# Gated state recurrence, then grouped top-four expert feed-forward with a shared expert

A Trainium2 kernel in raw Bass, and a series of changes to it. Each change is traced through the code, then its result is given.

Five engine blocks run side by side and are ordered only by explicit semaphores. A first phase walks 32 pairs of 128-token tiles: tokens are normalised and transposed, the gated recurrence and the shared feed-forward are computed with fp32r operands split into a high and a low part, and, one group of four tiles at a time, each token is routed to four of 32 experts. Gpsimd scatters the routed rows by indirect DMA from four rotating `rows` slots into `slot_rows`. A second phase loops over the experts with the two weight buffers of `w_hl`, taking 256 rows at a time through `up` and `down`, and gpsimd adds the results into `y_dram`, holding on `y_ready` and `added`. A closing loop over 32 chunks loads `y_dram`, applies `Silu` into rotating PSUM banks and stores the output.

## The inputs

The reference program's inputs, by name, type and shape:

~~~text
L0_attn_x: float32 [4, 2048, 256]
L0_attn_W_in: float32 [256, 264]
L0_attn_b_in: float32 [264]
L0_attn_W_g: float32 [264, 8]
L0_attn_b_g: float32 [8]
L0_attn_W_out: float32 [264, 256]
L0_attn_b_out: float32 [256]
L0_ffn_wg: float32 [32, 256]
L0_ffn_w1: float32 [32, 256, 256]
L0_ffn_w2: float32 [32, 256, 256]
L0_ffn_w3: float32 [32, 256, 256]
L0_ffn_sw1: float32 [256, 256]
L0_ffn_sw2: float32 [256, 256]
L0_ffn_sw3: float32 [256, 256]
~~~

## The kernel

This version passes the check below. Parts that the changes do not touch are left out, as marked.

~~~python
import concourse.bass as bass
from concourse import mybir
from contextlib import ExitStack
F32 = mybir.dt.float32
F32R = mybir.dt.float32r
BF16 = mybir.dt.bfloat16
I32 = mybir.dt.int32
U32 = mybir.dt.uint32
ALU = mybir.AluOpType
ACT = mybir.ActivationFunctionType
X = mybir.AxisListType.X
P = 128
D = 256
KD = D // P
B, S = 4, 2048
N = B * S
TILES = N // P
GT = 4
GN = GT * P
GROUPS = N // GN
SD = 8
E = 32
EG = 8
KEEP_GROUPS = 4
K = 4
CAP = int(1.25 * N * K / E)
PAIR = 2 * P
PAIRS = CAP // PAIR - 1
STRIDE = CAP + PAIR
LOGIT_ROW = 64
GATE_COLS = LOGIT_ROW + E
NORM_CHUNKS = ((0,), (1,), (2, 3), (4, 5, 6, 7), (8, 9, 10, 11), (12, 13, 14, 15))
ROW = D + 1 + E
TOK = D
WCOL = D + 1
FAR = 65536.0
CHUNK = 2
CHUNKS = TILES // CHUNK
SLOTS = 4
POOL_ADDS = range(13, CHUNKS - 1, 2)
A_PAIRS = N // PAIR
EPS_LN = 1e-5
EPS_W = 1e-9
MARKER = -8.0
MARK = 8.0
SCATTERS = 16 * GT * K
ALL_SCATTERED = 16 + SCATTERS * (GROUPS // SLOTS)
AHEAD = 2
EARLY = 3
FIRST_SPLITS = (23, 25, 27)
PREFILLS = EARLY * STRIDE // PAIR
NORM_STEPS = 4
ROUTE_STEPS = 32
def build(nc, x, w_in, b_in, w_g, b_g, w_out, b_out, wg, w1, w2, w3, sw1, sw2, sw3, out):
    ctx = ExitStack()
    with ctx:
        def sb(name, shape, dt=F32):
            return ctx.enter_context(nc.sbuf_tensor(name, shape, dt))
        def bank(name):
            return ctx.enter_context(nc.psum_tensor(name, [P, 512], F32))
        def sem(name):
            return ctx.enter_context(nc.semaphore(name))
        slot_rows = nc.dram_tensor("slot_rows", (E * STRIDE, ROW), F32).ap()
        y_dram = nc.dram_tensor("y_sum", (N, D), F32).ap()
# ... lines 65 to 74 left out
        acth = sb("acth", [P, KD * PAIR], F32R)
        actl = sb("actl", [P, KD * PAIR], F32R)
        yw = sb("yw", [P, 2, D])
        ident = sb("ident", [P, P])
        before = sb("before", [P, P], BF16)
        ones = sb("ones", [P, P], BF16)
        first_row = sb("first_row", [1, E], BF16)
        first_row_f = sb("first_row_f", [P, E])
        row_limit = sb("row_limit", [P, E])
        landed = sb("landed", [1, EARLY * AHEAD * SLOTS], I32)
        token = sb("token", [P, TILES])
        gate_bias = sb("gate_bias", [SD, 1])
        b_in_state = sb("b_in_state", [SD, 1])
        stats = sb("stats", [P, GT, 6])
        mean_var = sb("mean_var", [P, SLOTS * GT, 2])
        sd = sb("sd", [P, SLOTS * GT])
        rstd = sb("rstd", [P, SLOTS * GT])
        shift = sb("shift", [P, SLOTS * GT])
        logits = sb("logits", [P, GT, E])
# ... lines 94 to 112 left out
        with ExitStack() as first_phase:
            def sb_first(name, shape, dt=F32R):
                return first_phase.enter_context(nc.sbuf_tensor(name, shape, dt))
# ... lines 116 to 118 left out
            wgl = sb_first("wgl", [P, KD, GATE_COLS])
            logits_t = sb_first("logits_t", [E, PAIR], F32)
            wo = sb_first("wo", [P, D])
            state_hl = sb_first("state_hl", [P, GN])
        y_more = [sb(f"y_more{n}", [P, 2 * D]) for n in range(PAIRS)]
        meta = sb("meta", [P, 4, 2, 1 + E])
        flags = sb("flags", [1, E], I32)
        n_zeros = sb("n_zeros", [1, E], I32)
        n_rows = sb("n_rows", [1, E], I32)
        y_idx = sb("y_idx", [P, PAIRS + 1, 2], U32)
        gate, omg, states = raw[0:SD, 0, 0:PAIR], raw[0:SD, 1, 0:PAIR], raw[0:SD, 2, :]
        norm_scratch = [raw[:, 0, PAIR + n * SLOTS * GT:PAIR + (n + 1) * SLOTS * GT] for n in range(3)]
        sel = raw[:, 0, 2 * PAIR - GT * E:].rearrange("p (t e) -> p t e", t=GT)
        dest = raw[:, 1, PAIR:PAIR + GT * E].rearrange("p (t e) -> p t e", t=GT)
        counts, n_zeros_f, n_tmp = (logits[:, n, :] for n in range(3))
        seen_early = first_row_f[:, :].bitcast(BF16)[:, 0:GROUPS * EARLY].rearrange("p (g e) -> p g e", g=GROUPS)
        needed = raw[0:1, 0, PAIR:PAIR + EARLY * AHEAD * GROUPS]
        needed_sum = raw[0:1, 0, PAIR + EARLY * AHEAD * GROUPS:PAIR + EARLY * AHEAD * (GROUPS + SLOTS)]
        has_fifth = seen_new[0:1, :].bitcast(I32)
        flags_f = logits[0:1, 3, :]
        zero_rows = rows[1][:, 0:2, :]
        row_in = [rows[0][:, 2:4, :], rows[1][:, 2:4, :], rows[2][:, 0:2, :], rows[0][:, 0:2, :], rows[2][:, 2:4, :]]
        y_flat = [yw[:, :, :].rearrange("p t c -> p (t c)")] + [t[:, :] for t in y_more]
        y_out = [flat.rearrange("p (t c) -> p t c", t=2) for flat in y_flat]
        scratch = s_all[:, :, :].rearrange("p t c -> p (t c)")
        at = [0]
        def carve(parts, n):
            at[0] += n
            return scratch[0:parts, at[0] - n:at[0]]
        s_win = carve(P, KD * (D + SD)).rearrange("p (k c) -> p k c", k=KD)
        s_wout = carve(P, KD * D).rearrange("p (k c) -> p k c", k=KD)
        s_wout8 = carve(SD, D)
        s_wg = carve(P, KD * SD).rearrange("p (k c) -> p k c", k=KD)
        s_wg8 = carve(SD, SD)
# ... lines 153 to 155 left out
        s_bout = carve(1, D)
        s_wint = carve(P, KD * D).rearrange("p (k c) -> p k c", k=KD)
        s_wint8 = carve(SD, D)
        s_one = carve(1, 1)
        bias_low = carve(1, D)
        s_norm = [carve(P, SLOTS * GT) for _ in range(3)]
        xt, pb = bank("xt"), bank("pb")
        h1, h3, yb, gb = bank("h1"), bank("h3"), bank("yb"), bank("gb")
        ls = [bank("ls0"), bank("ls1")]
        banks = [xt, pb, h1, h3, yb, gb] + ls
        def bank_tiles(c):
            return banks[c % len(banks)][:, :].rearrange("p (t c) -> p t c", t=CHUNK)
        pos = pb[:, 0:GT * E].rearrange("p (t e) -> p t e", t=GT)
        cnt, cnt_early = pb[:, 0:E], pb[0:1, 0:EARLY * (GROUPS - 1)]
        x_loaded = [sem(f"x_loaded{n}") for n in range(SLOTS)]
        win_loaded = sem("win_loaded")
        wr_loaded = sem("wr_loaded")
        setup_loaded = sem("setup_loaded")
        small_loaded = sem("small_loaded")
# ... lines 175 to 199 left out
        h1_ready = sem("h1_ready")
        h3_ready = sem("h3_ready")
        silu_ready = sem("silu_ready")
        act_ready = sem("act_ready")
        acth_ready = sem("acth_ready")
        actl_ready = sem("actl_ready")
        down_ready = sem("down_ready")
        z_ready = sem("z_ready")
        z_stored = sem("z_stored")
        lt_ready = sem("lt_ready")
        lg_ready = sem("lg_ready")
        lg_taken = sem("lg_taken")
        ls_ready = sem("ls_ready")
        ls_taken = sem("ls_taken")
        route_step = sem("route_step")
        centred = sem("centred")
        exp_ready = sem("exp_ready")
        chosen_ready = sem("chosen_ready")
        pos_ready = sem("pos_ready")
# ... lines 219 to 244 left out
        LOADS = 12
        def weight_view(w):
            return w.rearrange("(k p) n -> p k n", p=P)
        def raw_view(n):
            return raw[:, n, :].rearrange("p (k n) -> p k n", k=KD)
        def first_raw(n):
            return s_all[:, TILES - 6 + 2 * n:TILES - 4 + 2 * n, :]
# ... lines 252 to 259 left out
        def tail_tokens(c):
            return slice(CHUNK * P * c, CHUNK * P * (c + 1))
        def tail_tiles(c):
            return slice(CHUNK * c, CHUNK * (c + 1))
        def y_buf(c):
            flat, part = y_homes[c]
            return flat[:, part * CHUNK * D:(part + 1) * CHUNK * D].rearrange("p (t c) -> p t c", t=CHUNK)
        def is_zero(v):
            return isinstance(v, int) and v <= 0
        def norm_chunk(g):
            return next(n for n, groups in enumerate(NORM_CHUNKS) if g in groups)
        def norm_cols(chunk):
            groups = NORM_CHUNKS[chunk]
            return slice(groups[0] % SLOTS * GT, (groups[-1] % SLOTS + 1) * GT)
        def norm_column(g):
            return g % SLOTS * GT
        def region(i):
            return slice(i * PAIR, i * PAIR + PAIR)
        def expert_loop(eng, section):
            with eng.Fori(0, E // 2 - 2) as i:
                section(i * 2 + 2, 0)
                section(i * 2 + 3, 1)
            section(E - 2, 0)
            section(E - 1, 1)
        def next_fills(e, slot):
            return e + (1, 1, -1, 2)[slot]
        def adds_done(e, slot):
            return 32 * e - 32 * (slot > 0)
        def fifth_adds(fifths):
            return 32 * fifths + 32
        def adds_before(e, slot):
            return adds_done(e - (slot == 0), slot)
        class PairCounter:
# ... lines 293 to 308 left out
            def flag_behind(self, e):
                return self.eng.snap(self.behind[e])
            def next_flag(self):
                self.eng.reg_alu(self.flag, self.flags, 1, ALU.bitwise_and)
                self.eng.reg_alu(self.flags, self.flags, 1, ALU.logical_shift_right)
                return self.eng.snap(self.flag)
            def now(self):
                return self.eng.snap(self.pairs)
            def fifths_now(self):
                return self.eng.snap(self.fifths)
            def next(self, slot):
                self.eng.reg_add(self.pairs, self.pairs, 1)
                if slot == PAIRS:
                    self.eng.reg_add(self.fifths, self.fifths, 1)
        def slots(eng, count, body):
            for slot in range(PAIRS):
                body(slot)
            with eng.If(count.next_flag() > 0):
                body(PAIRS)
        @block.sync
        def _(sp):
# ... lines 330 to 353 left out
            def store_z(q):
                sp.wait_ge(z_ready, 2 * q + 2)
                sp.dma_start(y_dram[bass.ds(q * PAIR, PAIR), :].rearrange("(t p) c -> p t c", p=P),
                             yw[:, :, :]).then_inc(z_stored, 16)
            with sp.Fori(0, A_PAIRS - 2) as q:
                store_z(q)
            def load_raw(e, n, expert=None):
                expert = e if expert is None else expert
                sp.wait_ge(wh_ready, 3 * e + 1 + n)
                sp.wait_ge(wl_ready, 3 * e + 1 + n)
                sp.dma_start(raw_view(n), (w1, w3, w2)[n][bass.ds(expert, 1), :, :]
                             .rearrange("a (k p) n -> p (a k) n", p=P)).then_inc(raw_loaded[n], 16)
# ... lines 366 to 380 left out
            def rows_landed(e, j):
                first = (e * AHEAD + max(j - 1, 0)) * SLOTS
                return [sp.value_load(landed[0:1, first + n:first + n + 1], min_val=16 + SCATTERS * (n == 0),
                                      max_val=ALL_SCATTERED) for n in range(SLOTS)]
            def ask_rows(e, j, buf):
                sp.dma_start(row_in[buf], slot_rows[bass.ds(e * STRIDE + j * PAIR, PAIR), :]
                             .rearrange("(t p) c -> p t c", p=P)).then_inc(row_loaded[buf], 16)
# ... lines 388 to 403 left out
            def is_fifth(e):
                return sp.value_load(has_fifth[0:1, bass.ds(e, 1)], min_val=0, max_val=1)
            def section(e):
                fifth = is_fifth(e)
                with sp.If(fifth > 0):
                    load_rows(e, PAIRS, PAIRS - 1)
                    load_rows(e + 1, 0, PAIRS, zeros_too=True)
                with sp.If(fifth < 1):
                    load_rows(e + 1, 0, PAIRS - 1, zeros_too=True)
                for n in range(3):
                    if isinstance(e, int) and e == E - 2:
                        load_raw(e + 2, n, 0)
                    else:
                        load_raw(e + 2, n)
                        if n == 0:
                            store_zeros(e + 2)
                    load_rows(e + 1, n + 1, n)
# ... lines 421 to 428 left out
            sp.wait_ge(state_high2, A_PAIRS)
            sp.wait_ge(dispatch_ready, GROUPS)
            for n in range(3):
                load_raw(1, n)
# ... lines 433 to 481 left out
            for c in range(CHUNKS):
                if c in POOL_ADDS:
                    sp.wait_ge(out_ready_pool, POOL_ADDS.index(c) + 1)
                else:
                    sp.wait_ge(out_ready, sum(n not in POOL_ADDS for n in range(c + 1)))
                sp.dma_start(out_flat[tail_tokens(c), :].rearrange("(t p) c -> p t c", p=P),
                             s_all[:, tail_tiles(c), :]).then_inc(out_stored, 16)
            sp.wait_ge(out_stored, 16 * CHUNKS)
        @block.gpsimd
        def _(pool):
            pool.memset(ident[:, :], 0.0).then_inc(consts_ready, 1)
            pool.memset(before[:, :], 0.0).then_inc(consts_ready, 1)
            pool.memset(ones[:, :], 1.0).then_inc(consts_ready, 1)
            pool.iota(first_row_f[:, :], [[STRIDE, E]], 0, 0, allow_small_or_imprecise_dtypes=True).then_inc(consts_ready, 1)
            pool.iota(row_limit[:, :], [[STRIDE, E]], CAP, 0, allow_small_or_imprecise_dtypes=True).then_inc(consts_ready, 1)
            pool.iota(token[:, :], [[P, TILES]], 0, 1, allow_small_or_imprecise_dtypes=True).then_inc(consts_ready, 1)
            pool.wait_ge(consts_ready, 6)
            pool.affine_select(out=ident[:, :], in_=ident[:, :], compare_op=ALU.not_equal, fill=1.0, base=0,
                               pattern=[[-1, P]], channel_multiplier=1).then_inc(consts_ready, 1)
            pool.affine_select(out=before[:, :], in_=before[:, :], compare_op=ALU.is_ge, fill=1.0, base=0,
                               pattern=[[-1, P]], channel_multiplier=1).then_inc(consts_ready, 1)
            pool.memset(zero_rows[:, :, 0:TOK], 0.0).then_inc(consts_ready, 1)
            pool.memset(zero_rows[:, :, WCOL:ROW], 0.0).then_inc(consts_ready, 1)
            pool.wait_ge(consts_ready, 10)
            pool.memset(zero_rows[:, :, TOK:TOK + 1], FAR).then_inc(zero_ready, 1)
            slot_bound = pool.to_reg(E * STRIDE - 1)
            token_bound = pool.to_reg(N - 1)
            def hold(sm, value):
                pool.wait_ge(sm, value)
                pool.sem_inc(held, 1)
            for n in range(SLOTS):
                pool.dma_start(primer[0:1, :], wg[n:n + 1, 0:1]).then_inc(scattered[n], 16)
                pool.wait_ge(scattered[n], 16)
            pool.wait_ge(prefilled, 16 * PREFILLS)
            count = PairCounter(pool, "pool")
            def add_pair(buf, fifth=False):
                p = count.now()
                for t in range(2):
                    hold(y_ready, 2 * p + t + 3)
                    pool.indirect_dma_start(
                        y_dram, bass.IndirectOffsetOnAxis(y_idx[:, buf, t:t + 1], 0), y_out[buf][:, t, :], None,
                        bounds_check=token_bound, oob_is_err=False, compute_op=ALU.add).then_inc(added[buf], 16)
                count.next(PAIRS if fifth else 0)
            for g in range(GROUPS):
                slot = g % SLOTS
                hold(dispatch_ready, g + 1)
                for t in range(GT):
                    if t == 1:
                        hold(actl_ready, 2 * (2 * g + 2))
                    elif t == 2 and g < GROUPS - 1:
                        hold(h3_ready, 2 * g + 3)
                    elif t == 3 and g < GROUPS - 1:
                        hold(actl_ready, 2 * (2 * g + 3))
                    elif t == 3:
                        pool.wait_ge(z_stored, 16 * A_PAIRS)
                        add_pair(0)
                    for k in range(K):
                        pool.indirect_dma_start(
                            slot_rows, bass.IndirectOffsetOnAxis(dest_idx[slot][:, t, k:k + 1], 0),
                            rows[slot][:, t, :], None, bounds_check=slot_bound, oob_is_err=False
                        ).then_inc(scattered[slot], 16)
            def all_added(e):
                for slot in range(PAIRS):
                    pool.wait_ge(added[slot], adds_done(e, slot))
                pool.wait_ge(added[PAIRS], fifth_adds(count.fifths_now()))
            def section(e, w_slot):
                def body(slot):
                    add_pair(slot, slot == PAIRS)
                    if slot == 0:
                        all_added(e)
                slots(pool, count, body)
            add_pair(1)
            add_pair(2)
            for n in range(EARLY):
                pool.wait_ge(added[n], 32)
            add_pair(3)
            add_pair(PAIRS)
            pool.wait_ge(counts_ready, 3)
            count.load_flags()
            expert_loop(pool, section)
            fifth_of_0, fifth_of_1 = count.flag_behind(0), count.flag_behind(1)
            add_pair(0)
            all_added(E)
            pool.sem_inc(held, 1)
            with pool.If(fifth_of_0 > 0):
                add_pair(PAIRS, True)
            add_pair(1)
            pool.wait_ge(added[1], adds_done(E + 1, 1))
            hold(added[PAIRS], fifth_adds(count.fifths_now()))
            with pool.If(fifth_of_1 > 0):
                add_pair(PAIRS, True)
            add_pair(2)
            pool.wait_ge(added[2], adds_done(E + 1, 2))
            pool.wait_ge(added[PAIRS], fifth_adds(count.fifths_now()))
            pool.sem_inc(held, 1)
            hold(xh_ready, count.now() + (A_PAIRS + 1))
            hold(xl_ready, count.now() + (A_PAIRS + 1))
            for c in range(CHUNKS):
                pool.dma_start(y_buf(c), y_dram[tail_tokens(c), :].rearrange("(t p) c -> p t c", p=P)
                               ).then_inc(y_loaded[c], 16)
            for c in POOL_ADDS:
                pool.wait_ge(gated, c + 1)
                nc.gpsimd.tensor_tensor(s_all[:, tail_tiles(c), :], s_all[:, tail_tiles(c), :],
                                        x_all[:, tail_tiles(c), :], ALU.add).then_inc(out_ready_pool, 1)
        @block.tensor
        def _(pe):
            mm = nc.tensor.matmul
            pe.wait_ge(win_loaded, 16)
            pe.wait_ge(consts_ready, 8)
            for j in range(KD):
                for k in range(KD):
                    nc.tensor.transpose(xt[:, j * D + k * P:j * D + k * P + P], s_win[:, k, j * P:j * P + P], ident[:, :])
            for k in range(KD):
                last = nc.tensor.transpose(pb[0:SD, k * P:k * P + P], s_win[:, k, D:D + SD], ident[:, :])
            last.then_inc(setup_pe, 1)
            pe.wait_ge(wr_loaded, 16)
            for k in range(KD):
                last = nc.tensor.transpose(h1[:, k * E:k * E + E], s_wr[:, k * P:k * P + P], ident[0:E, 0:E])
            last.then_inc(setup_pe, 1)
            pe.wait_ge(setup_loaded, 32)
            pe.wait_ge(small_loaded, 96)
            pe.wait_ge(dve_consts, DVE_CONSTS)
            pe.wait_ge(setup_act, 1)
            pe.wait_ge(setup_dve, 1)
# ... lines 606 to 616 left out
            for j in range(KD):
                mm(ls[0][0:1, 0:D], s_bin[:, j:j + 1], s_wout[:, j, :], start=(j == 0), stop=False)
            mm(ls[0][0:1, 0:D], s_one, s_bout, start=False, stop=True).then_inc(setup_pe, 1)
            def transposes(rows_t):
                for k in range(KD):
# ... lines 622 to 624 left out
                last.then_inc(xt_ready, 1)
            def up(p, wts, cols, between=None):
                pe.wait_ge(xh_ready, p + 1)
                pe.wait_ge(xl_ready, p + 1)
                for n, (dst, taken, made) in enumerate(((h1, silu_ready, h1_ready), (h3, act_ready, h3_ready))):
                    if not is_zero(p):
                        pe.wait_ge(taken, p)
                    for m in range(KD):
                        for k in range(KD):
                            out = dst[:, m * PAIR:m * PAIR + PAIR]
                            high = wts[:, 2 * n, k, m * P:m * P + P]
                            low = wts[:, 2 * n + 1, k, m * P:m * P + P]
                            mm(out, high, xh[:, k, cols], start=(k == 0), stop=False)
                            mm(out, low, xh[:, k, cols], start=False, stop=False)
                            ins = mm(out, high, xl[:, k, cols], start=False, stop=(k == KD - 1))
                    ins.then_inc(made, 1)
                    if n == 0 and between is not None:
                        between()
            def down(p, wts, taken):
                for sm, v in taken:
                    if not is_zero(v):
                        pe.wait_ge(sm, v)
                pe.wait_ge(acth_ready, 2 * p + 2)
                pe.wait_ge(actl_ready, 2 * p + 2)
                for t in range(2):
# ... lines 650 to 679 left out
            def add_states(p, i):
                pe.wait_ge(state_high2, p + 1)
                pe.wait_ge(state_low, p + 1)
                for t in range(2):
                    cols = slice(i * PAIR + t * P, i * PAIR + t * P + P)
                    mm(ls[t][:, 0:D], state_hl[:, cols], wo[:, :], start=False, stop=True).then_inc(ls_ready, 1)
            def transpose_tokens(p):
                pe.wait_ge(xn_ready, 2 * p + 2)
                if p > 0:
                    pe.wait_ge(xh_ready, p)
                    pe.wait_ge(xl_ready, p)
                    pe.wait_ge(lg_taken, p)
                transposes(rows[p // 2 % SLOTS][:, p % 2 * 2:p % 2 * 2 + 2, :])
            def gate_inputs(p):
# ... lines 694 to 706 left out
            def logit_transposes(p):
                pe.wait_ge(lt_ready, p + 1)
                for t in range(2):
                    last = nc.tensor.transpose(xt[:, t * E:t * E + E], logits_t[:, t * P:t * P + P], ident[0:E, 0:E])
                last.then_inc(lg_ready, 1)
# ... lines 712 to 716 left out
            logit_transposes(0)
            pe.wait_ge(wh_ready, 3)
            pe.wait_ge(wl_ready, 3)
            for p in range(A_PAIRS):
                g, i = divmod(p, 2)
# ... lines 722 to 727 left out
                def meanwhile():
# ... lines 729 to 734 left out
                    if p == A_PAIRS - 2:
                        pe.wait_ge(seen_ready, GROUPS)
                        pe.wait_ge(pos_taken, GROUPS - 1)
                        mm(cnt_early, ones[:, 0:1], seen_early[:, 1:GROUPS, :].rearrange("p g e -> p (g e)"),
                           start=True, stop=True).then_inc(cnt_ready, 1)
                    if p == A_PAIRS - 1:
                        pe.wait_ge(counts_ready, 1)
# ... lines 742 to 747 left out
            def look_ahead(q, buf, fills):
                pe.wait_ge(row_loaded[buf], fills * 16)
                pe.wait_ge(xh_ready, q + A_PAIRS)
                pe.wait_ge(xl_ready, q + A_PAIRS)
                transposes(row_in[buf])
            def down_before(q, wts):
                down(q + (A_PAIRS - 1), wts, [(y_ready, q * 2)])
            look_ahead(0, PAIRS - 1, 1)
            down(A_PAIRS - 1, w_hl[1], [(z_ready, 2 * A_PAIRS - 2)])
            pe.wait_ge(seen_ready, GROUPS + 1)
            pe.wait_ge(pos_taken, GROUPS)
            mm(cnt, ones[:, :], seen[:, :], start=True, stop=True).then_inc(cnt_ready, 1)
            def pair(w_slot, next_buf, next_fill, w_before):
                q = count.now()
                up(q + A_PAIRS, w_hl[w_slot], bass.ds((q % 2) * PAIR, PAIR),
                   lambda: look_ahead(q + 1, next_buf, next_fill))
                if w_before is not None:
                    down_before(q, w_hl[w_before])
            def splits_ready(e):
                pe.wait_ge(wh_ready, e * 3 + 6)
                pe.wait_ge(wl_ready, e * 3 + 6)
            def section(e, w_slot):
                def body(slot):
                    pair(w_slot, slot, count.fifths_now() + 1 if slot == PAIRS else next_fills(e, slot),
                         w_slot if slot > 0 else 1 - w_slot)
                    count.next(slot)
                splits_ready(e)
                slots(pe, count, body)
            def step(w_slot, next_buf, next_fill, w_before, slot=0):
                pair(w_slot, next_buf, next_fill, None if w_before is None else w_before)
                count.next(slot)
            splits_ready(0)
            step(0, 0, 1, None)
            pe.wait_ge(z_ready, 2 * A_PAIRS)
            step(0, 1, 1, 0)
            step(0, 3, 2, 0)
            splits_ready(1)
            step(1, 0, 2, 0)
            step(1, 1, 2, 1)
# ... lines 787 to 792 left out
            with pe.If(count.flag_behind(0) > 0):
                step(0, 1, next_fills(E, 1), 0, PAIRS)
            pe.wait_ge(wh_ready, (E + 1) * 3 + 5)
            pe.wait_ge(wl_ready, (E + 1) * 3 + 5)
            step(1, 2, next_fills(E, 2), 0)
            splits_ready(E + 1)
# ... lines 799 to 802 left out
        def _(sc):
            av = nc.scalar.activation
            n_setup = [0]
            def done(ins):
                n_setup[0] += 1
                ins.then_inc(setup_act, 1)
            sc.dma_start(s_wg, w_g[0:D, :].rearrange("(k p) c -> p k c", p=P)).then_inc(small_loaded, 16)
            sc.dma_start(s_wg8, w_g[D:D + SD, :]).then_inc(small_loaded, 16)
            sc.dma_start(s_bin, b_in[0:D].rearrange("(k p) -> p k", p=P),
                           allow_slow_non_contiguous=True).then_inc(small_loaded, 16)
            sc.dma_start(b_in_state[:, :], b_in[D:D + SD].rearrange("(p a) -> p a", a=1)).then_inc(small_loaded, 16)
            sc.dma_start(s_bg, b_g.rearrange("(p a) -> p a", a=1)).then_inc(small_loaded, 16)
            sc.dma_start(s_bout, b_out.rearrange("(a p) -> a p", a=1)).then_inc(small_loaded, 16)
            def norm_sd(chunk):
                sc.wait_ge(var_ready, chunk + 1)
                cols = norm_cols(chunk)
                av(sd[:, cols], sd[:, cols], ACT.Sqrt).then_inc(sd_ready, 1)
            def normalise(g, tiles):
# ... lines 821 to 826 left out
                for t in tiles:
                    c = norm_column(g) + t
                    av(rows[slot][:, t, 0:D], x_all[:, g * GT + t, :], ACT.Identity, bias=shift[:, c:c + 1],
                       scale=rstd[:, c:c + 1]).then_inc(xn_ready, 1)
            sc.wait_ge(dve_consts, 1)
            av(warm[:, :], s_one, ACT.Sqrt)
            norm_sd(0)
            sc.wait_ge(setup_pe, 1)
            done(av(s_wint, xt[:, :].rearrange("p (j c) -> p j c", j=KD), ACT.Copy))
            sc.wait_ge(dve_consts, DVE_CONSTS)
            normalise(0, range(2))
            sc.wait_ge(setup_pe, 2)
# ... lines 839 to 848 left out
            def split_high(wts, loads, matrices=range(3)):
                for n in matrices:
                    sc.wait_ge(raw_loaded[n], loads)
                    av(wts[:, 2 * n, :, :], raw_view(n), ACT.Copy).then_inc(wh_ready, 1)
            assert n_setup[0] == SETUP_ACT
            def exps(g):
                sc.wait_ge(centred, g + 1)
                av(ex[:, :, :], ex[:, :, :], ACT.Exp).then_inc(exp_ready, 1)
            def take_s(p):
                if p == A_PAIRS - 3:
                    sc.wait_ge(wl_ready, 6)
                for t in range(2):
                    sc.wait_ge(ls_ready, 2 * p + t + 1)
                    av(s_all[:, 2 * p + t, :], ls[t][:, 0:D], ACT.Copy).then_inc(ls_taken, 1)
            def take_logits_t(p):
                sc.wait_ge(gb_ready, p + 1)
                if p > 0:
                    sc.wait_ge(lg_ready, p)
                av(logits_t[:, :], gb[LOGIT_ROW:GATE_COLS, 0:PAIR], ACT.Copy).then_inc(lt_ready, 1)
            def take_logits(p):
                g, i = divmod(p, 2)
# ... lines 870 to 872 left out
                av(logits[:, 2 * i:2 * i + 2, :], xt[:, 0:2 * E].rearrange("p (t e) -> p t e", t=2), ACT.Copy
                   ).then_inc(lg_taken, 1)
            def xhigh(p, cols, wait=None):
                sc.wait_ge(xt_ready, p + 1)
                if wait is not None:
                    sc.wait_ge(*wait)
                av(xh[:, :, cols], xt[:, :].rearrange("p (k t) -> p k t", k=KD), ACT.Copy).then_inc(xh_ready, 1)
            def silu(p):
                sc.wait_ge(h1_ready, p + 1)
                if not is_zero(p):
                    sc.wait_ge(actl_ready, 2 * p)
                av(act[:, :], h1[:, :], ACT.Silu).then_inc(silu_ready, 1)
            def act_high(p):
                sc.wait_ge(act_ready, p + 1)
                if not is_zero(p):
                    sc.wait_ge(down_ready, p)
                av(acth[:, :], act[:, :], ACT.Copy).then_inc(acth_ready, 2)
            def take_z(p):
                sc.wait_ge(down_ready, p + 1)
                if not is_zero(p):
                    sc.wait_ge(z_stored, 16 * p)
                av(yw[:, :, :].rearrange("p t c -> p (t c)"), yb[:, :], ACT.Copy).then_inc(z_ready, 2)
            def gates(p):
                sc.wait_ge(gb_ready, p + 1)
                if is_zero(p):
                    sc.wait_ge(wl_ready, 3)
                else:
                    sc.wait_ge(states_ready, p)
                av(gate, gb[0:SD, 0:PAIR], ACT.Tanh, bias=gate_bias[:, :], scale=0.5).then_inc(tanh_ready, 1)
                sc.wait_ge(tanh_ready, p + 1)
                av(omg, gate, ACT.Copy, bias=0.5, scale=-0.5).then_inc(omg_ready, 1)
# ... lines 904 to 920 left out
            for p in range(A_PAIRS):
# ... lines 922 to 942 left out
                if p in FIRST_SPLITS:
                    n = FIRST_SPLITS.index(p)
                    sc.wait_ge(first_loaded, 48)
                    av(w_hl[0][:, 2 * n, :, :], first_raw(n), ACT.Copy).then_inc(wh_ready, 1)
            xhigh(A_PAIRS, region(0), (h3_ready, A_PAIRS - 1))
            take_z(A_PAIRS - 1)
            count = PairCounter(sc, "act")
            def pair(splits=(), w_next=None, loads=None, after_down=False, slot=0, at_once=()):
                q = count.now()
                p = q + A_PAIRS
                if at_once:
                    sc.wait_ge(h3_ready, p)
                    split_high(w_hl[w_next], loads, at_once)
                silu(p)
                xhigh(p + 1, bass.ds(((q + 1) % 2) * PAIR, PAIR), (h3_ready, p))
                act_high(p)
                if after_down:
                    sc.wait_ge(down_ready, p)
                if splits:
                    split_high(w_hl[w_next], loads, splits)
                count.next(slot)
            def section(e, w_slot):
                def body(slot):
                    if slot < 3:
                        pair((slot,), 1 - w_slot, e * 16 + 32, slot == 0, slot)
                    else:
                        pair(slot=slot)
                slots(sc, count, body)
# ... lines 971 to 983 left out
            for c in range(CHUNKS):
                sc.wait_ge(y_loaded[c], 16)
                if c >= len(banks):
                    sc.wait_ge(gated, c + 1 - len(banks))
                av(bank_tiles(c), y_buf(c), ACT.Silu).then_inc(silu_y, 1)
        @block.vector
        def _(ve):
            v = nc.vector
            n_const = [0]
            def const(ins):
                n_const[0] += 1
                ins.then_inc(dve_consts, 1)
            const(v.memset(s_one, 1.0))
            const(v.memset(wo[:, :].bitcast(F32), 0.0))
            for values, n in ((g_max, EG), (g_top, 8), (masked, E), (e_top, 8)):
                const(v.memset(values[:, :, n:n + 4], MARKER))
            const(v.memset(wgh[:, :, :].bitcast(F32), 0.0))
            const(v.memset(wgl[:, :, :].bitcast(F32), 0.0))
            const(v.memset(state_hl[0:96, :].bitcast(F32), 0.0))
            const(v.memset(state_hl[96:P, :].bitcast(F32), 1.0))
            ve.wait_ge(consts_ready, 8)
            const(v.tensor_copy(first_row[:, :], first_row_f[0:1, :]))
            assert n_const[0] == DVE_CONSTS
            ve.wait_ge(dve_consts, DVE_CONSTS)
            v.memset(seen_early[:, 0, :], 0.0)
            v.memset(seen[:, :], 0.0).then_inc(seen_ready, 1)
            def settled(sm, value, n=0):
                ve.wait_ge(sm, value)
                v.memset(pad[:, n:n + 1], 0.0)
            def statistics(g):
                ve.wait_ge(x_loaded[g % SLOTS], g // SLOTS * 16 + 16)
                if g > 0:
                    ve.wait_ge(mean_ready, g * GT)
# ... lines 1017 to 1021 left out
            def variances(chunk):
                cols = norm_cols(chunk)
                ve.wait_ge(mean_ready, (NORM_CHUNKS[chunk][-1] + 1) * GT)
                v.tensor_scalar(sd[:, cols], mean_var[:, cols, 1], EPS_LN, None, ALU.add).then_inc(var_ready, 1)
            def norm_link(ins, value):
                ins.then_inc(norm_step, 1)
                ve.wait_ge(norm_step, value)
# ... lines 1029 to 1049 left out
            def done(ins):
                n_setup[0] += 1
                ins.then_inc(setup_dve, 1)
# ... lines 1053 to 1073 left out
            def split_low(wts, splits, matrices=range(3)):
                for n in matrices:
                    ve.wait_ge(wh_ready, splits + n)
                    v.tensor_tensor(wts[:, 2 * n + 1, :, :], raw_view(n), wts[:, 2 * n, :, :].bitcast(F32),
                                    ALU.subtract).then_inc(wl_ready, 1)
            def xlow(p, cols, wait=None):
                ve.wait_ge(xh_ready, p + 1)
                if wait is not None:
                    ve.wait_ge(*wait)
                v.tensor_tensor(xl[:, :, cols], xt[:, :].rearrange("p (k t) -> p k t", k=KD),
                                xh[:, :, cols].bitcast(F32), ALU.subtract).then_inc(xl_ready, 1)
            def gate_act(p):
                ve.wait_ge(h3_ready, p + 1)
                ve.wait_ge(silu_ready, p + 1)
                v.tensor_tensor(act[:, :], act[:, :], h3[:, :], ALU.mult).then_inc(act_ready, 1)
            def act_low(p):
                ve.wait_ge(acth_ready, 2 * p + 2)
                v.tensor_tensor(actl[:, :], act[:, :], acth[:, :].bitcast(F32), ALU.subtract).then_inc(actl_ready, 2)
            def recurrence(p, i, starts):
# ... lines 1093 to 1103 left out
            def states_low(p, i):
                ve.wait_ge(state_high, p + 1)
                v.tensor_tensor(state_hl[32:32 + SD, region(i)], states[:, region(i)],
                                state_hl[0:SD, region(i)].bitcast(F32), ALU.subtract).then_inc(state_low, 1)
            step = [0]
            def route_link(g, ins):
                step[0] += 1
                ins.then_inc(route_step, 1)
                ve.wait_ge(route_step, g * ROUTE_STEPS + step[0])
            def route_unlinked(g, ins):
                step[0] += 1
                ins.then_inc(route_step, 1)
            def over(ap, shape):
                return ap.to_broadcast(shape)
            def route_centre(g):
                assert step[0] in (0, ROUTE_STEPS), step[0]
                step[0] = 0
                ve.wait_ge(lg_taken, 2 * g + 2)
                route_link(g, v.reduce_max(top[:, :], logits[:, :, :], X))
                v.tensor_tensor(ex[:, :, :], logits[:, :, :], over(top[:, :].unsqueeze(2), [P, GT, E]), ALU.subtract
                                ).then_inc(centred, 1)
            def route_groups(g, slot):
                ve.wait_ge(exp_ready, g + 1)
                step[0] += 1
                v.reduce_max(g_max[:, :, 0:EG], ex[:, :, :].rearrange("p t (g e) -> p t g e", g=EG), X
                             ).then_inc(route_step, 1)
                ve.wait_ge(route_step, g * ROUTE_STEPS + step[0])
                v.reduce_sum(total[:, :], ex[:, :, :], X)
                for t in range(GT):
# ... lines 1133 to 1135 left out
            def mark_best(g, marked, values, best):
# ... lines 1137 to 1140 left out
                step[0] += GT
                ve.wait_ge(route_step, g * ROUTE_STEPS + step[0])
            def route_experts(g):
                mark_best(g, g_marked, g_max, g_top)
# ... lines 1145 to 1148 left out
            def route_chosen(g):
# ... lines 1150 to 1153 left out
                mark_best(g, e_marked, masked, e_top)
                v.tensor_scalar(chosen[:, :, :], e_marked[:, :, 0:E], MARK, None, ALU.is_ge).then_inc(chosen_ready, 1)
            def route_weights(g, slot):
                ve.wait_ge(chosen_ready, g + 1)
# ... lines 1158 to 1174 left out
            def route_send(g, slot):
# ... lines 1176 to 1178 left out
                step[0] += GT
                ve.wait_ge(route_step, g * ROUTE_STEPS + step[0])
                v.tensor_scalar(dest_idx[slot][:, :, :], dest_top[:, :, 0:K], -1.0, None, ALU.add
                                ).then_inc(dispatch_ready, 1)
# ... lines 1183 to 1187 left out
            def count_link(ins):
                steps[0] += 1
                ins.then_inc(count_step, 1)
                ve.wait_ge(count_step, steps[0])
# ... lines 1192 to 1201 left out
            def zeros_again():
                ve.wait_ge(scattered[1], ALL_SCATTERED)
                v.memset(zero_rows[:, :, 0:TOK], 0.0)
                v.memset(zero_rows[:, :, WCOL:ROW], 0.0)
                v.memset(zero_rows[:, :, TOK:TOK + 1], FAR).then_inc(zero_ready, 1)
# ... lines 1207 to 1234 left out
            for p in range(A_PAIRS):
# ... lines 1236 to 1258 left out
                else:
# ... lines 1260 to 1281 left out
                    if p in FIRST_SPLITS:
                        n = FIRST_SPLITS.index(p)
                        ve.wait_ge(wh_ready, 4 + n)
                        v.tensor_tensor(w_hl[0][:, 2 * n + 1, :, :], first_raw(n),
                                        w_hl[0][:, 2 * n, :, :].bitcast(F32), ALU.subtract).then_inc(wl_ready, 1)
            count = PairCounter(ve, "dve")
            def take_meta(q, buf, fills):
                ve.wait_ge(row_loaded[buf], fills * 16)
                v.tensor_copy(meta[:, bass.ds(q % 4, 1), :, :].rearrange("p a t c -> p (a t) c"),
                              row_in[buf][:, :, TOK:ROW]).then_inc(meta_taken, 1)
# ... lines 1292 to 1303 left out
            def pair(next_buf, next_fill, before, splits=(), w_next=None, split=None, after_down=False, slot=0, at_once=()):
                q = count.now()
                p = q + A_PAIRS
                if at_once:
                    split_low(w_hl[w_next], split, at_once)
                take_meta(q + 1, next_buf, next_fill)
                xlow(p + 1, bass.ds(((q + 1) % 2) * PAIR, PAIR), (h3_ready, p))
                gate_act(p)
                act_low(p)
                if before is not None:
                    take_y_before(q, *before)
                if after_down:
                    ve.wait_ge(down_ready, p)
                if splits:
                    split_low(w_hl[w_next], split, splits)
                count.next(slot)
            def section(e, w_slot):
                def body(slot):
                    fifths = count.fifths_now()
                    args = (slot, fifths + 1 if slot == PAIRS else next_fills(e, slot),
                            (e - 1 if slot == 0 else e, slot,
                             fifth_adds(fifths) if slot == PAIRS else adds_before(e, slot)))
                    if slot < 3:
                        pair(*args, splits=(slot,), w_next=1 - w_slot, split=e * 3 + 7, after_down=slot == 0, slot=slot)
                    else:
                        pair(*args, slot=slot)
                slots(ve, count, body)
# ... lines 1331 to 1358 left out
SETUP_ACT = 8
SETUP_DVE = 8
DVE_CONSTS = 11
_INS = ["L0_attn_x", "L0_attn_W_in", "L0_attn_b_in", "L0_attn_W_g", "L0_attn_b_g", "L0_attn_W_out", "L0_attn_b_out",
        "L0_ffn_wg", "L0_ffn_w1", "L0_ffn_w2", "L0_ffn_w3", "L0_ffn_sw1", "L0_ffn_sw2", "L0_ffn_sw3"]
def kernel(**inputs):
# ... lines 1365 to 1369 left out
    for name in _INS:
        a = np.ascontiguousarray(inputs[name])
        arrays[name] = a
        args.append(nc.dram_tensor(name, a.shape, mybir.dt.from_np(a.dtype), kind="ExternalInput").ap())
    out = nc.dram_tensor("out", (B, S, D), F32, kind="ExternalOutput").ap()
# ... lines 1375 to 1378 left out
~~~

## The check

Each version is built for the chip and then run in the instruction-level simulator with its race detector on. The run must end, and the outputs must be finite and agree with the reference within bounds. A version can fail by a data race (a PSUM bank conflict among them), a semaphore race, a deadlock, NaN or inf, wrong values, a read of memory that it has not written, or a refusal by the build. The simulator fills memory that was never written with NaN and refuses most reads of bytes that still belong to an earlier tile.

## Change 1, to the kernel above

~~~diff
--- before.py
+++ after.py
@@ -757,24 +757,29 @@
             pe.wait_ge(seen_ready, GROUPS + 1)
             pe.wait_ge(pos_taken, GROUPS)
             mm(cnt, ones[:, :], seen[:, :], start=True, stop=True).then_inc(cnt_ready, 1)
-            def pair(w_slot, next_buf, next_fill, w_before):
+            def pair(w_slot, next_buf, next_fill, w_before, split=None):
                 q = count.now()
                 up(q + A_PAIRS, w_hl[w_slot], bass.ds((q % 2) * PAIR, PAIR),
                    lambda: look_ahead(q + 1, next_buf, next_fill))
+                if split is not None:
+                    splits_ready(split)
                 if w_before is not None:
                     down_before(q, w_hl[w_before])
+            def up_splits_ready(e):
+                pe.wait_ge(wh_ready, e * 3 + 5)
+                pe.wait_ge(wl_ready, e * 3 + 5)
             def splits_ready(e):
                 pe.wait_ge(wh_ready, e * 3 + 6)
                 pe.wait_ge(wl_ready, e * 3 + 6)
             def section(e, w_slot):
                 def body(slot):
                     pair(w_slot, slot, count.fifths_now() + 1 if slot == PAIRS else next_fills(e, slot),
-                         w_slot if slot > 0 else 1 - w_slot)
+                         w_slot if slot > 0 else 1 - w_slot, e if slot == 1 else None)
                     count.next(slot)
-                splits_ready(e)
+                up_splits_ready(e)
                 slots(pe, count, body)
-            def step(w_slot, next_buf, next_fill, w_before, slot=0):
-                pair(w_slot, next_buf, next_fill, None if w_before is None else w_before)
+            def step(w_slot, next_buf, next_fill, w_before, slot=0, split=None):
+                pair(w_slot, next_buf, next_fill, w_before, split)
                 count.next(slot)
             splits_ready(0)
             step(0, 0, 1, None)
~~~

The tensor engine's `section` now waits for `e * 3 + 5` splits on `wh_ready` and `wl_ready` at its start, and for the sixth inside `pair` at slot 1, between `up` and `down_before`. Two things are to be checked: whether every `up` before that later wait reads only matrices that the count `e * 3 + 5` covers, and whether every `down` on expert `e`'s third matrix follows `splits_ready(e)`.

`up` reads `wts[:, 2 * n, k, ...]` and `wts[:, 2 * n + 1, k, ...]` for n of 0 and 1: slices 0 to 3 of its weight buffer. The shared weights take counts 1 to 3, and expert 0 takes 4, 5 and 6 (`ve.wait_ge(wh_ready, 4 + n)`). The vector engine's `split=e * 3 + 7` for the next expert continues this, so matrix n of expert e is count 3e + 4 + n. Both splitting queues are FIFO and, in the printed `section`, take n in slot order. A count of `e * 3 + 5` covers matrices 0 and 1, all that the `up` of slots 0 and 1 reads.

At slot 0 `w_before` is `1 - w_slot`, the previous expert. Its `splits_ready` ran at its own slot 1, or as the printed `splits_ready(1)` for expert 1. At slot 1 `splits_ready(split)` stands between `up` and `down_before`; slots 2, 3 and 4 follow in program order, and the count never falls. The kernel above awaited the same count at the section's start, so its producers need only earlier tensor work, and the later wait is met.

Verdict: it passes the check.

Result: the version passed the check.

## Change 2, to the kernel above

This one passes the check and is taken as given; some later changes start from it.

~~~diff
--- before.py
+++ after.py
@@ -1001,7 +1001,7 @@
             const(v.memset(wgl[:, :, :].bitcast(F32), 0.0))
             const(v.memset(state_hl[0:96, :].bitcast(F32), 0.0))
             const(v.memset(state_hl[96:P, :].bitcast(F32), 1.0))
-            ve.wait_ge(consts_ready, 8)
+            ve.wait_ge(consts_ready, 9)
             const(v.tensor_copy(first_row[:, :], first_row_f[0:1, :]))
             assert n_const[0] == DVE_CONSTS
             ve.wait_ge(dve_consts, DVE_CONSTS)
~~~

## Change 3, on top of change 2

~~~diff
--- before.py
+++ after.py
@@ -1004,7 +1004,6 @@
             ve.wait_ge(consts_ready, 9)
             const(v.tensor_copy(first_row[:, :], first_row_f[0:1, :]))
             assert n_const[0] == DVE_CONSTS
-            ve.wait_ge(dve_consts, DVE_CONSTS)
             v.memset(seen_early[:, 0, :], 0.0)
             v.memset(seen[:, :], 0.0).then_inc(seen_ready, 1)
             def settled(sm, value, n=0):
~~~

The change removes the vector engine's wait on its own `dve_consts` between the copy into `first_row` and the memsets of `seen_early` and `seen`. Two things are to be checked: whether the copy's read of `first_row_f` is ordered before the memset of `seen_early`, which is a view of the same bytes, and whether later vector accesses to the buffers set by `const` are ordered after those writes.

The copy reads `first_row_f[0:1, :]`, 32 fp32 values, bytes 0 to 127 of partition 0. `seen_early` is the first 48 columns of `first_row_f[:, :].bitcast(BF16)`, so `seen_early[:, 0, :]` is three bf16 columns, bytes 0 to 5 of every partition. The copy is the eleventh `const`; the removed wait for 11 was what held the memset until the copy completed. Now the memset follows directly, with no semaphore between. The vector engine's FIFO queue orders starts and does not by itself show an earlier op complete when the next one starts: the Trainium skill's VectorE page calls the gap between ops start-to-start, not a data-visibility fence. The write to bytes 0 to 5 is unordered against the read, which is a data race.

A chip would copy the same values: the iota puts 0.0 and 1536.0 first, and those six bytes, value 0 and the low half of value 1, are already zero. The check judges the missing order all the same.

The removed line was also the only printed vector wait on `dve_consts`. Later vector accesses to the other `const` buffers stand behind this memset, so the race on `first_row_f` is met first.

Verdict: it fails with a data race.

Result: the version failed with a data race.

~~~text
RaceCondition: Single-core race (core 0)
WRITE(first_row_f) without proper synchronization with prior op READ(first_row_f) which is DVE instruction #11, but this WRITE is only synchronized with DVE instructions through #0.
Prior Instruction I-10302 : DVE TensorCopy wait:S[consts_ready]>=9 out=[dt.bfloat16@first_row_set:[[32, 1], [1, 32]]] in=[dt.float32@first_row_f_set:[[32, 1], [1, 32]]]  update:S[dve_consts]++1
Current Instruction I-10303 : DVE Memset out=[dt.bfloat16@first_row_f_set:[[64, 128], [1, 3]]] mode=Const constant=0 
~~~

## Change 4, on top of change 2

~~~diff
--- before.py
+++ after.py
@@ -81,7 +81,7 @@
         first_row = sb("first_row", [1, E], BF16)
         first_row_f = sb("first_row_f", [P, E])
         row_limit = sb("row_limit", [P, E])
-        landed = sb("landed", [1, EARLY * AHEAD * SLOTS], I32)
+        iota_f = sb("iota_f", [P, E])
         token = sb("token", [P, TILES])
         gate_bias = sb("gate_bias", [SD, 1])
         b_in_state = sb("b_in_state", [SD, 1])
@@ -125,6 +125,7 @@
         flags = sb("flags", [1, E], I32)
         n_zeros = sb("n_zeros", [1, E], I32)
         n_rows = sb("n_rows", [1, E], I32)
+        landed = sb("landed", [1, EARLY * AHEAD * SLOTS], I32)
         y_idx = sb("y_idx", [P, PAIRS + 1, 2], U32)
         gate, omg, states = raw[0:SD, 0, 0:PAIR], raw[0:SD, 1, 0:PAIR], raw[0:SD, 2, :]
         norm_scratch = [raw[:, 0, PAIR + n * SLOTS * GT:PAIR + (n + 1) * SLOTS * GT] for n in range(3)]
@@ -494,15 +495,16 @@
             pool.memset(ones[:, :], 1.0).then_inc(consts_ready, 1)
             pool.iota(first_row_f[:, :], [[STRIDE, E]], 0, 0, allow_small_or_imprecise_dtypes=True).then_inc(consts_ready, 1)
             pool.iota(row_limit[:, :], [[STRIDE, E]], CAP, 0, allow_small_or_imprecise_dtypes=True).then_inc(consts_ready, 1)
+            pool.iota(iota_f[:, :], [[1, E]], 0, 0, allow_small_or_imprecise_dtypes=True).then_inc(consts_ready, 1)
             pool.iota(token[:, :], [[P, TILES]], 0, 1, allow_small_or_imprecise_dtypes=True).then_inc(consts_ready, 1)
-            pool.wait_ge(consts_ready, 6)
+            pool.wait_ge(consts_ready, 7)
             pool.affine_select(out=ident[:, :], in_=ident[:, :], compare_op=ALU.not_equal, fill=1.0, base=0,
                                pattern=[[-1, P]], channel_multiplier=1).then_inc(consts_ready, 1)
             pool.affine_select(out=before[:, :], in_=before[:, :], compare_op=ALU.is_ge, fill=1.0, base=0,
                                pattern=[[-1, P]], channel_multiplier=1).then_inc(consts_ready, 1)
             pool.memset(zero_rows[:, :, 0:TOK], 0.0).then_inc(consts_ready, 1)
             pool.memset(zero_rows[:, :, WCOL:ROW], 0.0).then_inc(consts_ready, 1)
-            pool.wait_ge(consts_ready, 10)
+            pool.wait_ge(consts_ready, 11)
             pool.memset(zero_rows[:, :, TOK:TOK + 1], FAR).then_inc(zero_ready, 1)
             slot_bound = pool.to_reg(E * STRIDE - 1)
             token_bound = pool.to_reg(N - 1)
@@ -587,7 +589,7 @@
         def _(pe):
             mm = nc.tensor.matmul
             pe.wait_ge(win_loaded, 16)
-            pe.wait_ge(consts_ready, 8)
+            pe.wait_ge(consts_ready, 9)
             for j in range(KD):
                 for k in range(KD):
                     nc.tensor.transpose(xt[:, j * D + k * P:j * D + k * P + P], s_win[:, k, j * P:j * P + P], ident[:, :])
@@ -1004,7 +1006,6 @@
             ve.wait_ge(consts_ready, 9)
             const(v.tensor_copy(first_row[:, :], first_row_f[0:1, :]))
             assert n_const[0] == DVE_CONSTS
-            ve.wait_ge(dve_consts, DVE_CONSTS)
             v.memset(seen_early[:, 0, :], 0.0)
             v.memset(seen[:, :], 0.0).then_inc(seen_ready, 1)
             def settled(sm, value, n=0):
~~~

The change adds an iota into `iota_f`, adjusts `consts_ready` thresholds, moves `landed` after the first-phase buffers, and removes the vector engine's wait on `dve_consts`. Two things are to be checked: whether any bytes `landed` shares with first-phase tensors are written only after their last use, and whether the copy's read of `first_row_f` is ordered before the memset of `seen_early`, a view of it.

`landed` is allocated after the `first_phase` stack closes and can take bytes of those tensors. That question belongs to the end of phase A, where the early count's matmul stands at `p == A_PAIRS - 2`. The thresholds are consistent: the new iota makes seven increments before `pool.wait_ge(consts_ready, 7)` and eleven before the wait for 11, and 9 covers both `affine_select`. The vector engine's setup comes long before pair 30, so its order decides first.

There the copy reads 32 fp32 values of `first_row_f` in partition 0 and raises `dve_consts` to 11 when it completes. The next instruction is now `v.memset(seen_early[:, 0, :], 0.0)`. `seen_early` is a bf16 view of `first_row_f`, and its first three columns are bytes 0 to 5, which the copy reads. With the wait for 11 gone, no semaphore separates the two; FIFO issue gives the order of starts and not the completion of the read. The write races with the read. A chip would lose nothing, since value 0 and the low half of 1536.0 are zero already, but the detector judges the order.

Verdict: it fails with a data race.

Result: the version failed with a data race.

~~~text
RaceCondition: Single-core race (core 0)
WRITE(first_row_f) without proper synchronization with prior op READ(first_row_f) which is DVE instruction #11, but this WRITE is only synchronized with DVE instructions through #0.
Prior Instruction I-10303 : DVE TensorCopy wait:S[consts_ready]>=9 out=[dt.bfloat16@first_row_set:[[32, 1], [1, 32]]] in=[dt.float32@first_row_f_set:[[32, 1], [1, 32]]]  update:S[dve_consts]++1
Current Instruction I-10304 : DVE Memset out=[dt.bfloat16@first_row_f_set:[[64, 128], [1, 3]]] mode=Const constant=0 
~~~

## Change 5, to the kernel above

~~~diff
--- before.py
+++ after.py
@@ -140,6 +140,7 @@
         row_in = [rows[0][:, 2:4, :], rows[1][:, 2:4, :], rows[2][:, 0:2, :], rows[0][:, 0:2, :], rows[2][:, 2:4, :]]
         y_flat = [yw[:, :, :].rearrange("p t c -> p (t c)")] + [t[:, :] for t in y_more]
         y_out = [flat.rearrange("p (t c) -> p t c", t=2) for flat in y_flat]
+        last_z = y_out[PAIRS]
         scratch = s_all[:, :, :].rearrange("p t c -> p (t c)")
         at = [0]
         def carve(parts, n):
@@ -162,7 +163,7 @@
         xt, pb = bank("xt"), bank("pb")
         h1, h3, yb, gb = bank("h1"), bank("h3"), bank("yb"), bank("gb")
         ls = [bank("ls0"), bank("ls1")]
-        banks = [xt, pb, h1, h3, yb, gb] + ls
+        banks = [gb, ls[0], ls[1], pb, xt, h1, h3, yb]
         def bank_tiles(c):
             return banks[c % len(banks)][:, :].rearrange("p (t c) -> p t c", t=CHUNK)
         pos = pb[:, 0:GT * E].rearrange("p (t e) -> p t e", t=GT)
@@ -206,6 +207,7 @@
         down_ready = sem("down_ready")
         z_ready = sem("z_ready")
         z_stored = sem("z_stored")
+        last_z_stored = sem("last_z_stored")
         lt_ready = sem("lt_ready")
         lg_ready = sem("lg_ready")
         lg_taken = sem("lg_taken")
~~~

The change reorders `banks`, which `bank_tiles` indexes, and adds an alias `last_z` and a semaphore `last_z_stored`. Two things are to be checked: whether the last earlier access to each PSUM bank is ordered before the scalar engine's closing `Silu` writes it under the new order, and whether the kernel's semaphores, with one more, stay within the number available.

The scalar engine's closing loop waits for `y_loaded[c]` before each `Silu`, and for `gated` only from c = 8. Gpsimd issues all 32 `y_loaded` DMAs after one set of waits: `counts_ready` at 3 for the counts in `pb`; `y_ready` in every `add_pair`, which `down_before` uses as the sign that `yb` was taken; and the holds on `xh_ready` and `xl_ready`, raised by the second phase's two readers of `xt`. `h1` and `h3` were consumed to make the rows those adds carried, and `gb` and `ls` belong to the first phase. So `y_loaded[0]` carries the same order against tensor, vector and earlier scalar work as `y_loaded[7]`. Any bank free at c = 7 is free at c = 0. The new list names each of the eight banks once, and reuse at c still waits for `gated` at c - 7.

The printed lines use about 115 semaphores, 32 of them `y_loaded`. `last_z_stored` adds one, against 256 per NeuronCore on the Trainium skill's overview page. `y_out` has five entries, so `y_out[PAIRS]`, index 4, exists, and no instruction uses the alias.

Verdict: it passes the check.

Result: the version passed the check.
